# A change to a kernel

A Trainium2 kernel in raw Bass. Each change is traced through the code before it is run; then its result is given, and at the end why.

## The inputs

From the reference program:

~~~python
kernel_name = 'mk_hybrid_d1_jaxref_r8_9e6b59'
~~~

The reference program's inputs, by name, type and shape:

~~~text
L0_attn_a_x: float32 [8, 256, 256]
L0_attn_a_w_qkv: float32 [256, 768]
L0_attn_a_w_out: float32 [256, 256]
L0_attn_a_q_gain: float32 [16]
L0_attn_b_key: float32 [2, 256, 256]
L0_attn_b_value: float32 [2, 256, 256]
L0_attn_b_Wqkv: float32 [768, 256]
L0_attn_b_Wproj: float32 [256, 256]
L0_attn_b_bproj: float32 [256]
L0_ffn_router_w: float32 [256, 64]
L0_ffn_router_bias: float32 [64]
L0_ffn_wg: float32 [64, 256, 64]
L0_ffn_wu: float32 [64, 256, 64]
L0_ffn_wd: float32 [64, 64, 256]
L0_ffn_swg: float32 [2, 256, 256]
L0_ffn_swu: float32 [2, 256, 256]
L0_ffn_swd: float32 [2, 256, 256]
~~~

## The kernel

This version passes the check below. Parts that the changes do not touch are left out, as marked.

~~~python
from contextlib import ExitStack
import numpy as np
import concourse.bass as bass
from concourse import mybir
F32 = mybir.dt.float32
BF16 = mybir.dt.bfloat16
I32 = mybir.dt.int32
U32 = mybir.dt.uint32
ALU = mybir.AluOpType
ACT = mybir.ActivationFunctionType
AX = mybir.AxisListType
P = 128
B, S, D = 8, 256, 256
NT = B * S // P
TB = S // P
GT = 4
GROUPS = NT // GT
KC = D // P
H, HD = 16, 16
VW = 32
E, FF, K = 64, 64, 4
# ... lines 22 to 28 left out
EPS_LN, EPS_UNIT = 1e-5, 1e-6
# ... lines 30 to 36 left out
class Signal:
    def __init__(self, sem, per_run):
        self.sem, self.per_run = sem, per_run
# ... lines 40 to 56 stand in the diff
            return ctx.enter_context(nc.sbuf_tensor(name, shape, dt))
        def signal(name, per_run=0):
            return Signal(ctx.enter_context(nc.semaphore(name)), per_run)
        X = sb("X", [P, NT, D])
        stats = sb("stats", [P, NT, 6])
        mv = sb("mv", [P, NT, 2])
        ve = sb("ve", [P, NT])
        rstd = sb("rstd", [P, NT])
# ... lines 65 to 70 left out
        mhalf = sb("mhalf", [P, NT])
        xn = sb("xn", [P, TB, D])
        xt = sb("xt", [P, KC, S])
        ident = sb("ident", [P, P])
        cb = sb("cb", [P, 5 * P], BF16)
        identb, mask_s, mask_t, ltri, onesb = (cb[:, i * P:(i + 1) * P] for i in range(5))
# ... lines 77 to 86 stand in the diff
        wqk = [w[:, 0:1024].rearrange("p (c n) -> p c n", c=KC) for w in weights]
        wv = [w[:, 1024:1536].rearrange("p (c n) -> p c n", c=KC) for w in weights]
        wo = [w[:, 1536:2048].rearrange("p (c n) -> p c n", c=KC) for w in weights]
        bproj = sb("bproj", [P, D])
# ... lines 91 to 97 left out
        swd = sb("swd", [P, SC, D])
        oh = sb("oh", [P, NT, K, E], BF16)
# ... lines 100 to 102 left out
        big = sb("big", [P, 2 * NT * D])
        v_all = big[:, 0:NT * D].rearrange("p (i h d) -> p i h d", i=NT, h=H)
# ... lines 105 to 110 left out
        cload = arena[:, 0:5 * P]
        gu_slot = [arena[:, 2048 * i:2048 * i + 2048] for i in range(4)] + [weights[0][:, :]]
        down_slot = [arena[:, 8192 + 1024 * i:9216 + 1024 * i] for i in range(4)] + [tables[:, :]]
# ... lines 114 to 118 left out
        xpair = [big[:, 512 * i:512 * i + 512].rearrange("p (t d) -> p t d", t=2) for i in range(XRING)]
        gring = [spill[:, D * i:D * (i + 1)] for i in range(12)] + [tables[:, D * i:D * (i + 1)] for i in range(GRING - 12)]
# ... lines 121 to 131 stand in the diff
        ot = [tmp[:, 7168 + 256 * i:7424 + 256 * i] for i in range(2)]
        yrow = tmp[:, 7680:8192]
# ... lines 134 to 157 left out
        tiles = [tmp[:, 1792:1856], tmp[:, 1856:1920]]
# ... lines 159 to 177 left out
        zero = sb("zero", [P, D])
        ps = [ctx.enter_context(nc.psum_tensor(f"ps{i}", [P, 512], F32)) for i in range(8)]
        cload_in = signal("cload_in")
        consts_in, later_in, x_in = signal("consts_in"), signal("later_in"), [signal(f"x_in{q}") for q in range(4)]
# ... lines 182 to 194 stand in the diff
        vb_ready, vpad = signal("vb_ready", 8), signal("vpad", 1)
        s1_done, mx_ready, mT_done = signal("s1_done", 128), signal("mx_ready", 128), signal("mT_done", 16)
# ... lines 197 to 209 left out
        cum_ready, rp_ready = signal("cum_ready", GROUPS), signal("rp_ready", NT - GT)
        slot_ready, tef_ready, teT_done, te_ready = signal("slot_ready", 4), signal("tef_ready", 1), signal("teT_done", 1), signal("te_ready", 1)
        zeroed, scattered = signal("zeroed"), signal("scattered", 16 * NT * K)
# ... lines 213 to 220 left out
        y_zeroed = signal("y_zeroed")
        g_in = [signal(f"g_in{i}", 16 * NT * K // GRING) for i in range(GRING)]
# ... lines 223 to 230 stand in the diff
        for r in range(2):
            CONSTS += [(wqk[r], f"wqk{r}"), (wv[r], f"wv{r}"), (wo[r], f"wo{r}")]
        LATER = 16 * (len(CONSTS) - len(FIRST) - 1 + 6)
# ... lines 234 to 237 left out
        epsu = sb("epsu", [P, 1])[:, :]
        bias_added, stat_a = signal("bias_added"), signal("stat_a", 2 * B)
        yT1_done, yt1_ready, op1_done, x1_added = (signal(n) for n in ("yT1_done", "yt1_ready", "op1_done", "x1_added"))
        stat_b, settled = signal("stat_b"), signal("settled")
# ... lines 242 to 246 left out
        def barrier(e, name):
            barriers[name] = barriers.get(name, 0) + 1
            e.drain().then_inc(phase_end.sem, 1)
            e.wait_ge(phase_end.sem, 3 * barriers[name])
# ... lines 251 to 265 left out
                    e.dma_start(dn[FF * half:FF * half + FF, :, a, :], down[half, a]).then_inc(fixed_in[i].sem, 16)
        def score_bank(n):
# ... lines 268 to 280 stand in the diff
                             zero[:, :].rearrange("p (a d) -> p a d", a=1).broadcast_to([P, n, D])).then_inc(zeroed.sem, 16)
            for part in range(3):
                for half in range(2):
                    sp.dma_start(hot[KR + 8 * part:KR + 8 * part + 8, 8 * half:8 * half + 8], t["ident"][0:8, 0:8]).then_inc(later_in.sem, 16)
            sp.wait_ge(setup_done.sem, 2)
            for r in range(2):
                def store_parts(b):
                    sp.wait_ge(*p3_ready(r, b + 1))
                    dst = parts[b].rearrange("s q n -> (s q) n").rearrange("(d k h) n -> h d k n", d=HD, h=8)
                    for h8 in range(8):
                        sp.dma_start(dst[h8], pt[b % 2][HD * h8:HD * h8 + HD].rearrange("p s (c n) -> p (s c) n", c=4)
                                     ).then_inc(parts_stored[b % 2].sem, 16)
                def load_stack(b):
                    for side, dst in ((0, qs[b % 3]), (1, ks[b % 3])):
                        for n, term in enumerate(TERMS):
                            src = parts[b].rearrange("s q n -> (s q) n").rearrange("(d k h) n -> k d h n", d=HD, h=H)[term[side] * 2 + side]
# ... lines 297 to 331 left out
                if r == 0:
                    for b in range(B):
                        n = NTILE // B
                        sp.dma_start(yd.rearrange("(p a) d -> p a d", a=NTILE)[64:, b * n:b * n + n, :],
                                     zero[64:, :].rearrange("p (a d) -> p a d", a=1).broadcast_to([64, n, D])).then_inc(y_zeroed.sem, 16)
# ... lines 337 to 342 left out
            for i in range(0, NT, TB):
                sp.wait_ge(*g_used(1, (i + TB) * K))
                sp.dma_start(out_tiles[:, i:i + TB, :], X[:, i:i + TB, :]).then_inc(stored.sem, 16)
            sp.wait_ge(stored.sem, 16 * NT // TB)
        @block.gpsimd
# ... lines 348 to 360 stand in the diff
                    pool.tensor_copy(ks[i][KR:KM, :, :], hot[KR:KM, :].rearrange("p (h o) -> p h o", o=1).broadcast_to([KM - KR, H, S])
                                     ).then_inc(hot_ready.sem, 1)
# ... lines 363 to 365 left out
                else:
                    pool.wait_ge(*g_used(0, NT * K))
# ... lines 368 to 370 left out
                pool.wait_ge(*v_out(r, 8))
                pool.wait_ge(*p3_ready(r, B))
# ... lines 373 to 389 left out
                for s in range(B + 1):
# ... lines 391 to 396 left out
                    if s < B and r == 1:
                        xb = X[:, s * TB:s * TB + TB, :]
                        pool.wait_ge(*neg_spread(r, 2 * s + 1))
                        pool.tensor_tensor(xb, xb, bproj[:, :].rearrange("p (a d) -> p a d", a=1).broadcast_to([P, TB, D]),
                                           ALU.add).then_inc(bias_added.sem, 1)
                        pool.wait_ge(bias_added.sem, s + 1)
                    if s == 0:
                        for i in range(2):
# ... lines 405 to 412 stand in the diff
                pool.wait_ge(zeroed.sem, 16 * B)
                pool.wait_ge(*rn_ready(r, GT))
                pool.wait_ge(*rp_ready(r, NT - GT))
                for i in range(NT):
                    if i % 4 == 0:
                        pool.wait_ge(*slot_ready(r, i // 4 + 1))
                    for k in range(K):
                        pool.indirect_dma_start(xd[:, :], bass.IndirectOffsetOnAxis(ap=slot[:, i, k:k + 1], axis=0),
# ... lines 421 to 457 left out
        def _(pe):
# ... lines 459 to 468 left out
            def late_out(run, b):
                pe.wait_ge(*sg_ready(run, 2 * b + 2))
                pe.wait_ge(*sx_added(run, b))
                for tt in range(TB):
                    for ch in range(SC):
                        mm = pe.matmul(ps[6][:, tt * D:(tt + 1) * D], late_g[b - EARLY][:, ch, tt * P:(tt + 1) * P],
# ... lines 475 to 481 stand in the diff
                        pe.wait_ge(*xt_ready(r, s))
                        for tt in range(TB):
                            for c in range(KC):
# ... lines 485 to 530 stand in the diff
                    late_out(0, EARLY)
                    for b in range(B + 1):
                        project_step(b, b % 2, [b < B, b >= 1])
# ... lines 534 to 537 left out
                barrier(pe, "pe")
# ... lines 539 to 541 left out
                def scores(b, h):
# ... lines 543 to 547 left out
                    for tt in range(TB):
                        keys = (tt + 1) * P if causal(r) else S
                        at = tt * P if causal(r) else tt * S
# ... lines 551 to 612 left out
                for s in range(B + 2):
                    first, second, third = s < B, 1 <= s <= B, s >= 2
# ... lines 615 to 669 left out
                def logits(g):
# ... lines 671 to 674 left out
                    for a in range(GT):
                        at = a * E
# ... lines 677 to 680 left out
                def ranks(g):
# ... lines 682 to 684 left out
                    for a in range(GT):
                        at = ps[6][:, a * E:(a + 1) * E]
# ... lines 687 to 784 left out
        def _(act):
            def copy(dst, src):
                return act.activation(dst, src, ACT.Copy)
            act.wait_ge(x_in[3].sem, 16)
            for dst, name in CONSTS:
                if name not in FIRST:
                    act.dma_start(dst, t[name][:, 2048:] if name == "cload" else t[name]).then_inc((cload_in if name == "cload" else later_in).sem, 16)
            act.wait_ge(setup_done.sem, 3)
            def late_tanh(run, b, half):
                act.wait_ge(*gu_done(run, 2 * b + half + 1))
# ... lines 795 to 804 stand in the diff
                        act.wait_ge(*xT_done(r, s))
# ... lines 806 to 857 stand in the diff
                    for b in range(B + 1):
                        project_step(b, b % 2, [b < B, b >= 1])
                        if b < 2:
                            late_tanh(0, EARLY + 1, b)
                barrier(act, "act")
                def take_turned(b):
                    act.wait_ge(yT_done.sem, b + 1)
                    act.wait_ge(op_done.sem, b)
                    copy(yt, ps[6][:, :]).then_inc(yt_ready.sem, 1)
                def take_maxima(b, q):
                    act.wait_ge(*mT_done(r, b * 2 + q + 1))
                    act.wait_ge(*neg_spread(r, b * 2 + q - 1))
                    copy(negmax[KR:KM, q, :], ps[7][KR:KM, 0:S]).then_inc(neg_out.sem, 1)
# ... lines 871 to 880 left out
                for s in range(B + 2):
                    first, second, third = s < B, 1 <= s <= B, s >= 2
# ... lines 883 to 904 left out
                def exponents(g):
                    act.wait_ge(*nmx_ready(r, g + 1))
                    for a in range(GT):
                        at = a * E
# ... lines 909 to 957 left out
                if r == 1:
                    barrier(act, "act")
# ... lines 960 to 962 left out
        @block.vector
        def _(dve):
# ... lines 965 to 993 stand in the diff
                    dve.wait_ge(*g_in[i * TB * K + m](run, 16 * (b // 2 + 1) if isinstance(b, int) else (b - i + 2) * 8))
                    if k:
                        dve.wait_ge(*g_used(run, b * TB * K + (m - 1)))
                        settle()
                    at = bass.ds(b * TB + tt, 1)
                    xr = X[:, at, :].rearrange("p a d -> p (a d)")
                    dve.scalar_tensor_tensor(out=xr, in0=gring[i * TB * K + m], scalar=comb[:, at, k:k + 1].rearrange("p a o -> p (a o)"),
                                             in1=xr, op0=ALU.mult, op1=ALU.add).then_inc(g_used.sem, 1)
            def batch_norm(b):
                dve.wait_ge(*g_used(0, (b + 1) * TB * K))
                settle()
                for tt in range(TB):
                    dve.bn_stats(bstats[:, tt, :], X[:, bass.ds(b * TB + tt, 1), :].rearrange("p a d -> p (a d)")).then_inc(bstat_done.sem, 1)
# ... lines 1007 to 1027 left out
            def split_last(b):
                dve.wait_ge(*p2_ready(1, b + 1))
                dve.tensor_tensor(pt[b % 2][:, 2, :], res, pt[b % 2][:, 1, :], ALU.subtract).then_inc(p3_ready.sem, 1)
            def late_gate(run, b, half):
                dve.wait_ge(*sth_ready(run, 2 * b + half + 1))
                dve.scalar_tensor_tensor(out=late_th[half], in0=late_th[half], scalar=1.0, in1=ps[4][:, :],
                                         op0=ALU.add, op1=ALU.mult).then_inc(sga_ready.sem, 1)
                dve.wait_ge(*sga_ready(run, 2 * b + half + 1))
                settle()
                dve.scalar_tensor_tensor(out=late_g[b - EARLY][:, 2 * half:2 * half + 2, :].rearrange("p c n -> p (c n)"),
                                         in0=late_th[half], scalar=0.5, in1=ps[5][:, :],
                                         op0=ALU.mult, op1=ALU.mult).then_inc(sg_ready.sem, 1)
            def late_add(run, b):
                dve.wait_ge(*sd_done(run, b + 1))
                xb = X[:, b * TB:b * TB + TB, :]
# ... lines 1043 to 1089 stand in the diff
                        if b < B:
                            combine(0, b, b % 2, range(0, 2))
                        if b == 0:
# ... lines 1093 to 1163 left out
                for s in range(B + 2):
                    first, second, third = s < B, 1 <= s <= B, s >= 2
# ... lines 1166 to 1179 left out
                if r == 1:
                    dve.wait_ge(bias_added.sem, B)
                    for b in range(B + 1):
                        if b < B:
                            dve.wait_ge(op1_done.sem, b + 1)
                            xb = X[:, b * TB:b * TB + TB, :]
                            dve.tensor_tensor(xb, xb, ps[6 + b % 2][:, :].rearrange("p (t d) -> p t d", t=TB), ALU.add).then_inc(x1_added.sem, 1)
                        if b >= 1:
                            dve.wait_ge(x1_added.sem, b)
                            for i in range((b - 1) * TB, b * TB):
                                dve.bn_stats(stats[:, i, :], X[:, i, :]).then_inc(stat_a.sem, 1)
                barrier(dve, "dve")
                dve.wait_ge(*stat_a(r, 2 * B))
                for i in range(NT):
# ... lines 1194 to 1200 stand in the diff
                dve.memset(tiles[1], 0.0).then_inc(cum0.sem, 1)
                dve.tensor_scalar(old_at, iot[:, :], float(P), None, ALU.mult).then_inc(cum0.sem, 1)
# ... lines 1203 to 1307 left out
                def shared_gate(s):
                    for half in range(2):
                        lo, hi = half * 512, (half + 1) * 512
                        dve.wait_ge(*sth_ready(r, s * 2 + half + 1))
                        dve.scalar_tensor_tensor(out=sth[:, lo:hi], in0=sth[:, lo:hi], scalar=1.0, in1=ps[half][:, :],
                                                 op0=ALU.add, op1=ALU.mult).then_inc(sga_ready.sem, 1)
# ... lines 1314 to 1316 left out
                        dve.scalar_tensor_tensor(out=sg[s % 2][:, 2 * half:2 * half + 2, :].rearrange("p c n -> p (c n)"),
                                                 in0=sth[:, lo:hi], scalar=0.5, in1=ps[2 + half][:, :],
                                                 op0=ALU.mult, op1=ALU.mult).then_inc(sg_ready.sem, 1)
                def add_shared(s):
# ... lines 1321 to 1327 stand in the diff
                pick(0)
                place(0)
# ... lines 1330 to 1333 left out
                dve.wait_ge(*rp_ready(r, NT - GT))
# ... lines 1335 to 1394 left out
def constants():
    eye = np.eye(P, dtype=np.float32)
    cload = np.zeros((P, 2048 + 5 * P), np.float32)
    sel = cload[:, 0:2048].reshape(P, H, P)
    for part in range(3):
# ... lines 1400 to 1404 left out
    half = HD // 2
    rotm = np.zeros((P, P), np.float32)
# ... lines 1407 to 1410 left out
    cs = np.stack([np.cos(theta), np.sin(theta)]).astype(np.float32)
    cs = np.ascontiguousarray(cs[:, :, np.arange(P) % half].transpose(2, 0, 1))
    headsum = np.zeros((P, 32), np.float32)
    headsum[np.arange(P), np.arange(P) // HD] = 1.0
    headsel = np.zeros((P, 2 * KC, P), np.float32)
    for c in range(2 * KC):
        headsel[32 * c + np.arange(P) // HD, c, np.arange(P)] = 1.0
    return dict(cload=cload, ident=eye, rotm=rotm, cs=cs, headsum=headsum, headsel=headsel,
                iot=np.tile(np.arange(E, dtype=np.float32), (P, 1)), jcol=np.arange(P, dtype=np.float32)[:, None])
# ... lines 1420 to 1441 left out
def kernel(**inputs):
# ... lines 1443 to 1448 left out
    t["parts"] = nc.dram_tensor("parts", (B, 3, 2 * D, S), BF16, kind="Internal").ap()
# ... lines 1450 to 1454 left out
~~~

## The check

Each version is built for the chip and then run in the instruction-level simulator with its race detector on. The run must end, and the outputs must be finite and agree with the reference within bounds. A version can fail by a data race, a semaphore race, a deadlock, NaN or inf, wrong values, a read of memory that it has not written, or a refusal by the build. The simulator fills memory that was never written with NaN and refuses most reads of bytes that still belong to an earlier tile. The race detector takes semaphore waits and drains, with what follows from them, as order. Queue order serves between TensorE's matmuls and transposes, except in the row-tile case below; on another engine it does not order a compute instruction's write after an earlier compute instruction's read, whatever the distance. It also counts as data races, when nothing orders them, two engines on one PSUM bank and 32-partition quadrant, reads included; two matmuls from different row tiles of one tiling mode into one bank and quadrant; and two Pool instructions in which different Q7 cores both read or both write the same 16 partitions, the cores being counted from each operand's start partition. A wait on an engine's compute instruction covers its earlier compute instructions. Most reads of SBUF or PSUM bytes last written under another tensor's name are refused, padding included.

## Change 1, to the kernel above

~~~diff
--- before.py
+++ after.py
@@ -40,17 +40,6 @@
     def __call__(self, run, count):
         value = count + run * self.per_run
         return self.sem, (max(value, 0) if isinstance(value, int) else value)
-def pipeline(eng, items, depth, unroll, step):
-    first = 2 * depth
-    loops = (items - first) // unroll
-    flags = lambda s: [0 <= s - d < items for d in range(depth + 1)]
-    for s in range(first):
-        step(s, s % unroll, flags(s))
-    with eng.Fori(0, loops) as i:
-        for j in range(unroll):
-            step(i * unroll + (first + j), (first + j) % unroll, [True] * (depth + 1))
-    for s in range(first + loops * unroll, items + depth):
-        step(s, s % unroll, flags(s))
 def build(nc, t):
     with ExitStack() as ctx:
         def sb(name, shape, dt=F32):
@@ -77,10 +66,7 @@
         hot = sb("hot", [P, H])
         mparts = sb("mparts", [P, 2, TB, 24], BF16)
         negmax = sb("negmax", [P, 2, S], BF16)
-        rotm = sb("rotm", [P, P])
-        headsum = sb("headsum", [P, 32])
         tables = sb("tables", [P, 1024])
-        headsel = tables[:, 0:512].rearrange("p (c n) -> p c n", c=2 * KC)
         cs = tables[:, 512:1024].rearrange("p (a n) -> p a n", a=2)
         gain = sb("gain", [P, KC])
         weights = [sb(f"weights{r}", [P, 2048]) for r in range(2)]
@@ -121,11 +107,12 @@
         tmp = sb("tmp", [P, 8800])
         qr = [tmp[:, 0:1024], tmp[:, 1024:2048]]
         sq = tmp[:, 2048:3072]
-        nrm = tmp[:, 3072:3328]
-        rinv = tmp[:, 3328:3584]
-        qf = [tmp[:, 3584:4608], tmp[:, 4608:5632]]
+        ss, nrm, rinv = (tmp[:, 3072 + 64 * k:3136 + 64 * k] for k in range(3))
+        turned = [tmp[:, 3584:4096], tmp[:, 4096:4608]]
+        xts = [xt[:, :, :], tmp[:, 4608:5120].rearrange("p (c n) -> p c n", c=KC)]
         res = tmp[:, 5632:6656]
-        rt = tmp[:, 6656:7168]
+        cos4, sin4 = tmp[:, 7168:7680], tmp[:, 7680:8192]
+        xa = big[:, NT * D:].rearrange("p (i d) -> p i d", i=NT)
         pt = [arena[:, 8192 + 1536 * i:9728 + 1536 * i].bitcast(BF16).rearrange("p (s n) -> p s n", s=3) for i in range(2)]
         prob = [tmp[:, 512 * i:512 * i + 512] for i in range(8)]
         vb = [tmp[:, 4096 + 1024 * i:5120 + 1024 * i].rearrange("p (t h w) -> p t h w", t=TB, h=H) for i in range(3)]
@@ -182,13 +169,13 @@
         cast_done, setup_done = signal("cast_done"), signal("setup_done")
         phase_end = signal("phase_end")
         stat_done = signal("stat_done")
-        ve_ready, rstd_ready = signal("ve_ready", 2), signal("rstd_ready", 4)
+        ve_ready, rstd_ready = signal("ve_ready", 5), signal("rstd_ready", 6)
         xn_ready, xT_done, xt_ready = signal("xn_ready", 16), signal("xT_done", 8), signal("xt_ready", 8)
-        qk_done, qk_raw = signal("qk_done", 16), signal("qk_raw", 16)
+        qk_done, qk_raw = signal("qk_done", 16), signal("qk_raw")
         v_done, v_out = signal("v_done", 8), signal("v_out", 8)
         sq_ready, ss_done, nrm_ready = signal("sq_ready"), signal("ss_done"), signal("nrm_ready")
-        rinv_ready, spread_done, qn_ready, rot_done = signal("rinv_ready"), signal("spread_done"), signal("qn_ready"), signal("rot_done")
-        rope_ready, qf_ready = signal("rope_ready"), signal("qf_ready")
+        rinv_ready, table_done, qn_ready, turn_done = signal("rinv_ready"), signal("table_done"), signal("qn_ready"), signal("turn_done")
+        rope_ready, table_ready = signal("rope_ready"), signal("table_ready")
         p1_ready, res_ready, p2_ready, p3_ready = (signal(n, 8) for n in ("p1_ready", "res_ready", "p2_ready", "p3_ready"))
         parts_stored = [signal(f"parts_stored{i}", 16 * 8 * B // 2) for i in range(2)]
         stack_in = [signal(f"stack_in{i}", 16 * len(TERMS) * 2 * (3 if i < 2 else 2)) for i in range(3)]
@@ -223,8 +210,8 @@
         g_used = signal("g_used", NT * K)
         bstat_done, baggr_done = signal("bstat_done"), signal("baggr_done")
         bve_ready, bsd_ready, brstd_ready, stored = signal("bve_ready"), signal("bsd_ready"), signal("brstd_ready"), signal("stored")
-        FIRST = ("ident", "rotm", "headsum", "headsel", "cs", "gain", "wqk0", "wv0")
-        CONSTS = [(cload, "cload"), (ident[:, :], "ident"), (rotm[:, :], "rotm"), (headsum[:, :], "headsum"), (headsel, "headsel"),
+        FIRST = ("ident", "cs", "gain", "wqk0", "wv0")
+        CONSTS = [(cload, "cload"), (ident[:, :], "ident"),
                   (cs, "cs"), (gain[:, :], "gain"), (bproj[:, :], "bproj"), (rw[:, :, :], "rw"),
                   (rb[:, :], "rb"), (iot[:, :], "iot"), (jcol[:, :], "jcol"), (swg[:, :, :], "swg"),
                   (swu[:, :, :], "swu"), (swd[:, :, :], "swd")]
@@ -268,13 +255,18 @@
             return ps[(0, 1, 5)[n % 3]]
         def causal(r):
             return r == 0
+        def raw_bank(b, tt):
+            return ps[((1, 2), (4, 6))[b % 2][tt]]
         @block.sync
         def _(sp):
-            for q in range(4):
+            def load_x(q):
                 sp.dma_start(X[:, q * NT // 4:(q + 1) * NT // 4, :], x_tiles[:, q * NT // 4:(q + 1) * NT // 4, :]).then_inc(x_in[q].sem, 16)
+            load_x(0)
             for dst, name in CONSTS:
                 if name in FIRST:
                     sp.dma_start(dst, t[name]).then_inc(consts_in.sem, 16)
+            for q in range(1, 4):
+                load_x(q)
             def clear_tiles(b):
                 n = NTILE // B
                 sp.dma_start(xd.rearrange("(p a) d -> p a d", a=NTILE)[:, bass.ds(b * n, n), :],
@@ -348,13 +340,20 @@
         def _(pool):
             pool.memset(mhalf[:, :], -0.5).then_inc(vpad.sem, 1)
             pool.wait_ge(vpad.sem, 1)
-            def rsqrt_variance(run, n):
-                pool.wait_ge(*ve_ready(run, n))
+            def rsqrt_variance(run):
+                pool.wait_ge(*ve_ready(run, 5 if run == 0 else 1))
                 for tiles in (slice(0, GT), slice(GT, NT)):
                     pool.tensor_tensor(rstd[:, tiles], ve[:, tiles], mhalf[:, tiles], ALU.pow).then_inc(rstd_ready.sem, 1)
             for r in range(2):
                 if r == 0:
-                    rsqrt_variance(r, 1)
+                    for q in range(4):
+                        tiles = slice(4 * q, 4 * q + 4)
+                        pool.wait_ge(*ve_ready(r, q + 1))
+                        pool.tensor_tensor(rstd[:, tiles], ve[:, tiles], mhalf[:, tiles], ALU.pow).then_inc(rstd_ready.sem, 1)
+                        pool.wait_ge(*rstd_ready(r, q + 1))
+                        for i in range(4 * q, 4 * q + 4):
+                            pool.tensor_scalar(xa[:, i, :], X[:, i, :], mv[:, i, 0:1], rstd[:, i:i + 1],
+                                               ALU.subtract, ALU.mult).then_inc(xn_ready.sem, 1)
                     pool.wait_ge(cload_in.sem, 16)
                     pool.tensor_copy(cb[:, :], cload).then_inc(cast_done.sem, 1)
                 def mark_heads(i):
@@ -405,8 +404,8 @@
                             pool.wait_ge(*parts_stored[i](r, 128 * B // 2))
                         mark_heads(2)
                 pool.wait_ge(*neg_spread(r, 2 * B))
-                rsqrt_variance(r, 2 - r)
-                pool.wait_ge(*rstd_ready(r, 2 * (2 - r)))
+                rsqrt_variance(r)
+                pool.wait_ge(*rstd_ready(r, 6 if r == 0 else 2))
                 for i in range(GT, NT):
                     pool.tensor_scalar(xn_all[:, i, :], X[:, i, :], mv[:, i, 0:1], rstd[:, i:i + 1],
                                        ALU.subtract, ALU.mult).then_inc(rp_ready.sem, 1)
@@ -475,7 +474,40 @@
                                        swd[:, ch, :], start=(ch == 0), stop=(ch == SC - 1))
                 mm.then_inc(sd_done.sem, 1)
             for r in range(2):
-                barrier(pe, "pe")
+                if r == 1:
+                    barrier(pe, "pe")
+                def turn_x(b):
+                    pe.wait_ge(*xn_ready(r, b * 2 + 2))
+                    pe.wait_ge(*xt_ready(r, b))
+                    for tt in range(TB):
+                        for c in range(KC):
+                            mm = pe.transpose(ps[0][:, c * S + tt * P:c * S + tt * P + P],
+                                              xa[:, b * TB + tt, c * P:(c + 1) * P], ident[:, :])
+                    mm.then_inc(xT_done.sem, 1)
+                def rows_qk(b):
+                    pe.wait_ge(*xt_ready(r, b + 1))
+                    pe.wait_ge(qn_ready.sem, 2 * max(b - 1, 0))
+                    for tt in range(TB):
+                        for c in range(KC):
+                            mm = pe.matmul(raw_bank(b, tt)[:, :], xts[b % 2][:, c, tt * P:(tt + 1) * P], wqk[r][:, c, :],
+                                           start=(c == 0), stop=(c == KC - 1))
+                        mm.then_inc(qk_done.sem, 1)
+                def rows_v(b):
+                    pe.wait_ge(*v_out(r, b))
+                    for tt in range(TB):
+                        for c in range(KC):
+                            mm = pe.matmul(ps[3][:, tt * D:(tt + 1) * D], xts[b % 2][:, c, tt * P:(tt + 1) * P],
+                                           wv[r][:, c, :], start=(c == 0), stop=(c == KC - 1))
+                    mm.then_inc(v_done.sem, 1)
+                def turn_qk(b):
+                    pe.wait_ge(rope_ready.sem, 4 * (b + 1))
+                    pe.wait_ge(*res_ready(r, b))
+                    for side in range(2):
+                        for c in range(KC):
+                            for tt in range(TB):
+                                at = tt * 512 + side * D + c * P
+                                mm = pe.transpose(ps[5 + 2 * side][:, c * S + tt * P:c * S + tt * P + P], qr[b % 2][:, at:at + P], ident[:, :])
+                    mm.then_inc(turn_done.sem, 1)
                 def project_step(s, i, has):
                     if has[0]:
                         pe.wait_ge(*xn_ready(r, s * 2 + 2))
@@ -485,46 +517,38 @@
                                 mm = pe.transpose(ps[0][:, c * S + tt * P:c * S + tt * P + P],
                                                   xn[:, tt, c * P:(c + 1) * P], ident[:, :])
                         mm.then_inc(xT_done.sem, 1)
-                    if has[1] and r == 0:
-                        pe.wait_ge(sq_ready.sem, s)
-                        pe.wait_ge(nrm_ready.sem, s - 1)
-                        for c in range(2 * KC):
-                            mm = pe.matmul(ps[4][32 * c:32 * c + 32, 0:S], headsum[:, :], sq[:, c * S:(c + 1) * S],
-                                           start=True, stop=True)
-                        mm.then_inc(ss_done.sem, 1)
-                    if has[0]:
                         pe.wait_ge(*xt_ready(r, s + 1))
                         for side in range(2):
-                            pe.wait_ge(*qk_raw(r, s * 2))
+                            pe.wait_ge(qk_raw.sem, s * 2)
                             for j in range(2):
                                 col = side * D + j * P
                                 for c in range(KC):
                                     mm = pe.matmul(ps[1 + side][:, j * S:(j + 1) * S], wqk[r][:, c, col:col + P],
                                                    xt[:, c, :], start=(c == 0), stop=(c == KC - 1))
                             mm.then_inc(qk_done.sem, 1)
-                    if has[1] and r == 0:
-                        pe.wait_ge(rinv_ready.sem, s)
-                        pe.wait_ge(qn_ready.sem, (s - 1) * 3)
-                        for c in range(2 * KC):
-                            mm = pe.matmul(ps[5 + c // 2 * 2][:, c % 2 * S:c % 2 * S + S], headsel[:, c, :], rinv,
-                                           start=True, stop=True)
-                        mm.then_inc(spread_done.sem, 1)
-                    if has[0]:
                         pe.wait_ge(*v_out(r, s))
                         for tt in range(TB):
                             for c in range(KC):
                                 mm = pe.matmul(ps[3][:, tt * D:(tt + 1) * D], xt[:, c, tt * P:(tt + 1) * P],
                                                wv[r][:, c, :], start=(c == 0), stop=(c == KC - 1))
                         mm.then_inc(v_done.sem, 1)
-                    if has[1] and r == 0:
-                        pe.wait_ge(qn_ready.sem, s * 3)
-                        pe.wait_ge(rope_ready.sem, (s - 1) * 2)
-                        for side in range(2):
-                            mm = pe.matmul(ps[6][:, side * S:(side + 1) * S], rotm[:, :],
-                                           qf[1 - i][:, side * 512:side * 512 + S], start=True, stop=True)
-                        mm.then_inc(rot_done.sem, 1)
                 if r == 0:
-                    pipeline(pe, B, 2, 2, project_step)
+                    for a in range(2):
+                        for tt in range(TB):
+                            at = (a * TB + tt) * P
+                            mm = pe.transpose(ps[4][:, at:at + P], cs[:, a, tt * P:(tt + 1) * P], ident[:, :])
+                    mm.then_inc(table_done.sem, 1)
+                    turn_x(0)
+                    for s in range(B + 1):
+                        if s + 1 < B:
+                            turn_x(s + 1)
+                        if s == 1:
+                            pe.wait_ge(table_ready.sem, 6)
+                        if s < B:
+                            rows_qk(s)
+                            rows_v(s)
+                        if s >= 1:
+                            turn_qk(s - 1)
                 else:
                     late_in(0, EARLY, 0)
                     late_in(0, EARLY, 1)
@@ -795,10 +819,32 @@
                 act.wait_ge(*sg_ready(run, 2 * b + half - 1))
                 act.activation(late_th[half], ps[4][:, :], ACT.Tanh, scale=0.5).then_inc(sth_ready.sem, 1)
             for r in range(2):
-                barrier(act, "act")
+                if r == 1:
+                    barrier(act, "act")
+                def keep_x(b):
+                    act.wait_ge(*xT_done(r, b + 1))
+                    act.wait_ge(*v_done(r, max(b - 1, 0)))
+                    copy(xts[b % 2].rearrange("p c n -> p (c n)"), ps[0][:, :]).then_inc(xt_ready.sem, 1)
+                def square(b, tt):
+                    act.wait_ge(*qk_done(r, 2 * b + tt + 1))
+                    act.wait_ge(ss_done.sem, b)
+                    act.activation(sq[:, 512 * tt:512 * tt + 512], raw_bank(b, tt)[:, :], ACT.Square).then_inc(sq_ready.sem, 1)
+                def norms(b):
+                    act.wait_ge(ss_done.sem, b + 1)
+                    act.wait_ge(rinv_ready.sem, b)
+                    act.activation(nrm, ss, ACT.Sqrt, bias=epsu).then_inc(nrm_ready.sem, 1)
+                def gained_part(b):
+                    k = b % 2
+                    act.wait_ge(turn_done.sem, b + 1)
+                    act.wait_ge(*parts_stored[k](r, (b - k) * 64))
+                    for c in range(KC):
+                        act.activation(pt[k][:, 0, c * S:(c + 1) * S], ps[5][:, c * S:(c + 1) * S], ACT.Copy, scale=gain[:, c:c + 1])
+                    copy(pt[k][:, 0, 512:1024], ps[7][:, :]).then_inc(p1_ready.sem, 1)
+                def keep_v(b):
+                    act.wait_ge(*v_done(r, b + 1))
+                    copy(v_all[:, b * TB:b * TB + TB, :, :].rearrange("p t h d -> p (t h d)"), ps[3][:, :]).then_inc(v_out.sem, 1)
                 def project_step(s, i, has):
-                    last = 2 - r
-                    if has[0] and r == 1:
+                    if has[0]:
                         act.wait_ge(bve_ready.sem, s + 1)
                         act.activation(bsd[:, :], bve[:, :], ACT.Sqrt).then_inc(bsd_ready.sem, 1)
                         act.wait_ge(brstd_ready.sem, 2 * (s + 1))
@@ -806,52 +852,44 @@
                         for tt in range(TB):
                             act.activation(xn[:, tt, :], X[:, s * TB + tt, :], ACT.Identity, bias=bshift[:, tt:tt + 1],
                                            scale=brstd[:, tt:tt + 1]).then_inc(xn_ready.sem, 1)
-                    if has[0]:
                         act.wait_ge(*xT_done(r, s + 1))
                         act.wait_ge(*v_done(r, s))
                         copy(xt[:, :, :].rearrange("p c n -> p (c n)"), ps[0][:, :]).then_inc(xt_ready.sem, 1)
-                    if has[last] and r == 1:
+                    if has[1]:
                         second_part(s - 1, 1 - i)
-                    if has[1] and r == 0:
-                        act.wait_ge(rinv_ready.sem, s - 1)
-                        act.wait_ge(ss_done.sem, s)
-                        act.activation(nrm, ps[4][:, 0:S], ACT.Sqrt, bias=epsu).then_inc(nrm_ready.sem, 1)
-                    if has[last]:
-                        n = s - last
-                        k = i if r == 0 else 1 - i
-                    if has[last] and r == 0:
-                        act.wait_ge(qf_ready.sem, n + 1)
-                        first_part(n, k, qf[k])
-                    for side in range(2):
-                        if has[0]:
-                            if side == 0 and r == 0:
-                                act.wait_ge(qn_ready.sem, before(s, 3))
-                            elif side == 0:
-                                act.wait_ge(*res_ready(r, before(s, 1)))
+                    if has[0]:
+                        for side in range(2):
+                            if side == 0:
+                                act.wait_ge(*res_ready(r, max(s - 1, 0)))
                             act.wait_ge(*qk_done(r, s * 2 + side + 1))
                             act.activation(qr[i][:, side * 512:(side + 1) * 512], ps[1 + side][:, :], ACT.Copy,
-                                           scale=HD ** -0.5 if r == 1 and side == 0 else 1.0).then_inc(qk_raw.sem, 1)
-                        if has[last] and side == 0 and r == 0:
-                            second_part(n, k)
-                    if has[0]:
-                        act.wait_ge(*qk_raw(r, s * 2 + 2))
-                        if r == 0:
-                            act.wait_ge(ss_done.sem, s)
-                            act.activation(sq, qr[i], ACT.Square).then_inc(sq_ready.sem, 1)
-                        else:
-                            first_part(s, i, qr[i])
-                        act.wait_ge(*v_done(r, s + 1))
-                        copy(v_all[:, bass.ds(s * TB, TB), :, :].rearrange("p t h d -> p (t h d)"), ps[3][:, :]).then_inc(v_out.sem, 1)
+                                           scale=HD ** -0.5 if side == 0 else 1.0).then_inc(qk_raw.sem, 1)
+                        act.wait_ge(qk_raw.sem, s * 2 + 2)
+                        first_part(s, i, qr[i])
+                        keep_v(s)
                 def first_part(n, k, src):
                     act.wait_ge(*parts_stored[k](r, (n - (k if not isinstance(n, int) else n % 2)) * 64))
                     copy(pt[k][:, 0, :], src).then_inc(p1_ready.sem, 1)
                 def second_part(n, k):
                     act.wait_ge(*res_ready(r, n + 1))
                     copy(pt[k][:, 1, :], res).then_inc(p2_ready.sem, 1)
-                def before(n, per):
-                    return max((n - 1) * per, 0) if isinstance(n, int) else (n - 1) * per
                 if r == 0:
-                    pipeline(act, B, 2, 2, project_step)
+                    act.wait_ge(consts_in.sem, 16 * len(FIRST))
+                    keep_x(0)
+                    for s in range(B + 2):
+                        if s >= 2:
+                            gained_part(s - 2)
+                        if 1 <= s <= B:
+                            norms(s - 1)
+                        if s + 1 < B:
+                            keep_x(s + 1)
+                        if s < B:
+                            square(s, 0)
+                        if s >= 2:
+                            second_part(s - 2, s % 2)
+                        if s < B:
+                            square(s, 1)
+                            keep_v(s)
                 else:
                     late_tanh(0, EARLY, 0)
                     late_tanh(0, EARLY, 1)
@@ -965,29 +1003,21 @@
             dve.memset(zero[:, :], 0.0).then_inc(setup_done.sem, 1)
             dve.memset(spill[:, :], 0.0).then_inc(setup_done.sem, 1)
             dve.memset(epsu, EPS_UNIT).then_inc(setup_done.sem, 1)
-            for i in range(NT):
-                if i % (NT // 4) == 0:
-                    dve.wait_ge(x_in[i // (NT // 4)].sem, 16)
-                dve.bn_stats(stats[:, i, :], X[:, i, :]).then_inc(stat_b.sem, 1)
-            dve.wait_ge(stat_b.sem, NT)
-            for i in range(NT):
-                dve.bn_aggr(mv[:, i, :], stats[:, i, :]).then_inc(stat_done.sem, 1)
-            dve.wait_ge(stat_done.sem, NT)
-            dve.wait_ge(consts_in.sem, 16 * len(FIRST))
+            for q in range(4):
+                dve.wait_ge(x_in[q].sem, 16)
+                quarter = range(4 * q, 4 * q + 4)
+                for i in quarter:
+                    dve.bn_stats(stats[:, i, :], X[:, i, :]).then_inc(stat_b.sem, 1)
+                dve.wait_ge(stat_b.sem, 4 * q + 4)
+                for i in quarter:
+                    dve.bn_aggr(mv[:, i, :], stats[:, i, :]).then_inc(stat_done.sem, 1)
+                dve.wait_ge(stat_done.sem, 4 * q + 4)
+                dve.tensor_scalar(ve[:, 4 * q:4 * q + 4], mv[:, 4 * q:4 * q + 4, 1], EPS_LN, None, ALU.add).then_inc(ve_ready.sem, 1)
             stat_at = NT
             def settle():
                 dve.sem_inc(settled.sem, 1)
-            def make_rstd(r, n):
+            def make_rstd():
                 dve.tensor_scalar(ve[:, :], mv[:, :, 1], EPS_LN, None, ALU.add).then_inc(ve_ready.sem, 1)
-            def wait_rstd(r, n, b):
-                if isinstance(b, int) and b < 2:
-                    dve.wait_ge(*rstd_ready(r, 2 * n - 1 + b))
-            def normalise(b, done):
-                for tt in range(TB):
-                    at = bass.ds(b * TB + tt, 1)
-                    dve.tensor_scalar(xn[:, tt, :], X[:, at, :].rearrange("p a d -> p (a d)"),
-                                      mv[:, at, 0:1].rearrange("p a o -> p (a o)"), rstd[:, at],
-                                      ALU.subtract, ALU.mult).then_inc(done.sem, 1)
             def combine(run, b, i, terms=range(TB * K)):
                 for m in terms:
                     k, tt = m // TB, m % TB
@@ -1043,47 +1073,70 @@
                 dve.tensor_tensor(xb, xb, ps[6][:, :].rearrange("p (t d) -> p t d", t=TB), ALU.add).then_inc(sx_added.sem, 1)
                 dve.wait_ge(*sx_added(run, b + 1))
             for r in range(2):
-                barrier(dve, "dve")
+                if r == 1:
+                    barrier(dve, "dve")
+                def rope_tables():
+                    dve.wait_ge(consts_in.sem, 16 * len(FIRST))
+                    dve.wait_ge(table_done.sem, 1)
+                    for tt in range(TB):
+                        dve.tensor_copy(cos4[:, tt * 2 * P:tt * 2 * P + 2 * P].rearrange("p (s n) -> p s n", s=2),
+                                        ps[4][:, tt * P:tt * P + P].rearrange("p (s n) -> p s n", s=1).broadcast_to([P, 2, P])).then_inc(table_ready.sem, 1)
+                        for half in range(2):
+                            dst = sin4[:, tt * 2 * P:tt * 2 * P + 2 * P].rearrange("p (s h w) -> p s h w", s=2, w=HD)[:, :, :, 8 * half:8 * half + 8]
+                            at = (TB + tt) * P
+                            src = ps[4][:, at:at + P].rearrange("p (s h w) -> p s h w", s=1, w=HD)[:, :, :, 8 * half:8 * half + 8]
+                            dve.tensor_scalar(dst, src.broadcast_to([P, 2, 8, 8]), 2.0 * half - 1.0, None, ALU.mult).then_inc(table_ready.sem, 1)
+                    dve.wait_ge(table_ready.sem, 6)
+                def head_sums(b):
+                    dve.wait_ge(sq_ready.sem, 2 * b + 2)
+                    dve.tensor_reduce(ss, sq.rearrange("p (a w) -> p a w", w=HD), AX.X, ALU.add).then_inc(ss_done.sem, 1)
+                def remainder(b):
+                    part = pt[b % 2][:, 0, :]
+                    dve.wait_ge(*p1_ready(r, b + 1))
+                    dve.wait_ge(*p2_ready(r, b))
+                    dve.wait_ge(*p3_ready(r, b))
+                    for c in range(KC):
+                        dve.scalar_tensor_tensor(out=res[:, c * S:(c + 1) * S], in0=ps[5][:, c * S:(c + 1) * S], scalar=gain[:, c:c + 1],
+                                                 in1=part[:, c * S:(c + 1) * S], op0=ALU.mult, op1=ALU.subtract)
+                    dve.tensor_tensor(res[:, 512:1024], ps[7][:, :], part[:, 512:1024], ALU.subtract).then_inc(res_ready.sem, 1)
+                def last_part(b):
+                    dve.wait_ge(*p2_ready(r, b + 1))
+                    dve.tensor_tensor(pt[b % 2][:, 2, :], res, pt[b % 2][:, 1, :], ALU.subtract).then_inc(p3_ready.sem, 1)
+                def unit_rows(b):
+                    q = qr[b % 2]
+                    dve.wait_ge(nrm_ready.sem, b + 1)
+                    dve.reciprocal(rinv, nrm).then_inc(rinv_ready.sem, 1)
+                    dve.wait_ge(rinv_ready.sem, b + 1)
+                    dve.wait_ge(turn_done.sem, max(b - 1, 0))
+                    for tt in range(TB):
+                        dve.tensor_tensor(q[:, tt * 512:tt * 512 + 512].rearrange("p (h w) -> p h w", w=HD),
+                                          raw_bank(b, tt)[:, :].rearrange("p (h w) -> p h w", w=HD),
+                                          rinv[:, 32 * tt:32 * tt + 32].rearrange("p (h o) -> p h o", o=1).broadcast_to([P, 32, HD]),
+                                          ALU.mult).then_inc(qn_ready.sem, 1)
+                    dve.wait_ge(qn_ready.sem, 2 * b + 2)
+                    rows = q.rearrange("p (a n) -> p a n", a=4)[:, :, 0:P]
+                    pairs = q.rearrange("p (a h g w) -> p a h g w", a=4, g=2, w=8)
+                    dve.tensor_tensor(turned[0].rearrange("p (a n) -> p a n", a=4), rows, cos4.rearrange("p (a n) -> p a n", a=4),
+                                      ALU.mult).then_inc(rope_ready.sem, 1)
+                    for half in range(2):
+                        dve.tensor_tensor(turned[1].rearrange("p (a h g w) -> p a h g w", a=4, g=2, w=8)[:, :, :, half, :],
+                                          pairs[:, :, 0:8, 1 - half, :],
+                                          sin4.rearrange("p (a h g w) -> p a h g w", a=4, g=2, w=8)[:, :, :, half, :],
+                                          ALU.mult).then_inc(rope_ready.sem, 1)
+                    dve.wait_ge(rope_ready.sem, 4 * b + 3)
+                    dve.tensor_tensor(rows, turned[0].rearrange("p (a n) -> p a n", a=4), turned[1].rearrange("p (a n) -> p a n", a=4),
+                                      ALU.add).then_inc(rope_ready.sem, 1)
                 if r == 0:
-                    make_rstd(r, 1)
-                def project_step(s, i, has):
-                    if has[0]:
-                        dve.wait_ge(*xT_done(r, s))
-                        wait_rstd(r, 1, s)
-                        normalise(s, xn_ready)
-                    if has[2]:
-                        roped = qf[i].rearrange("p (a n) -> p a n", a=2)[:, :, 0:S]
-                        cos = cs[:, 0:1, :].broadcast_to([P, 2, S])
-                        sin = cs[:, 1:2, :].broadcast_to([P, 2, S])
-                        rt2 = rt.rearrange("p (a n) -> p a n", a=2)
-                        dve.wait_ge(rot_done.sem, s - 1)
-                        dve.tensor_tensor(rt2, ps[6][:, :].rearrange("p (a n) -> p a n", a=2), sin, ALU.mult).then_inc(rope_ready.sem, 1)
-                        dve.tensor_tensor(roped, roped, cos, ALU.mult).then_inc(rope_ready.sem, 1)
-                        dve.wait_ge(rope_ready.sem, (s - 1) * 2)
-                        dve.tensor_tensor(roped, roped, rt2, ALU.add).then_inc(qf_ready.sem, 1)
-                    if has[1]:
-                        dve.wait_ge(nrm_ready.sem, s)
-                        dve.wait_ge(spread_done.sem, s - 1)
-                        dve.reciprocal(rinv, nrm).then_inc(rinv_ready.sem, 1)
-                    if has[2]:
-                        n = s - 2
-                        src, part = qf[i], pt[i]
-                        dve.wait_ge(*p1_ready(r, n + 1))
-                        dve.wait_ge(*p2_ready(r, n))
-                        dve.wait_ge(*p3_ready(r, n))
-                        dve.tensor_tensor(res, src, part[:, 0, :], ALU.subtract).then_inc(res_ready.sem, 1)
-                        dve.wait_ge(*p2_ready(r, n + 1))
-                        dve.tensor_tensor(part[:, 2, :], res, part[:, 1, :], ALU.subtract).then_inc(p3_ready.sem, 1)
-                    if has[1]:
-                        raw, q = qr[1 - i], qf[1 - i]
-                        dve.wait_ge(spread_done.sem, s)
-                        for c in range(KC):
-                            dve.scalar_tensor_tensor(out=q[:, c * S:(c + 1) * S], in0=raw[:, c * S:(c + 1) * S],
-                                                     scalar=gain[:, c:c + 1], in1=ps[5][:, c * S:(c + 1) * S],
-                                                     op0=ALU.mult, op1=ALU.mult).then_inc(qn_ready.sem, 1)
-                        dve.tensor_tensor(q[:, 512:1024], raw[:, 512:1024], ps[7][:, :], ALU.mult).then_inc(qn_ready.sem, 1)
-                if r == 0:
-                    pipeline(dve, B, 2, 2, project_step)
+                    rope_tables()
+                    for s in range(1, B + 2):
+                        if s <= B:
+                            head_sums(s - 1)
+                        if s >= 2:
+                            remainder(s - 2)
+                        if s <= B:
+                            unit_rows(s - 1)
+                        if s >= 2:
+                            last_part(s - 2)
                 else:
                     late_gate(0, EARLY, 0)
                     for b in range(B + 1):
@@ -1194,7 +1247,7 @@
                     dve.bn_aggr(mv[:, i, :], stats[:, i, :]).then_inc(stat_done.sem, 1)
                 stat_at += NT
                 dve.wait_ge(stat_done.sem, stat_at)
-                make_rstd(r, 2 - r)
+                make_rstd()
                 dve.memset(cum[0], 0.0).then_inc(cum0.sem, 1)
                 dve.memset(one64, 1.0).then_inc(cum0.sem, 1)
                 dve.memset(limit, float(P)).then_inc(cum0.sem, 1)
@@ -1321,7 +1374,7 @@
                     dve.wait_ge(*sd_done(r, s + 1))
                     xb = X[:, s * TB:s * TB + TB, :]
                     dve.tensor_tensor(xb, xb, ps[4][:, :].rearrange("p (t d) -> p t d", t=TB), ALU.add).then_inc(sx_added.sem, 1)
-                dve.wait_ge(*rstd_ready(r, 2 * (2 - r) - 1))
+                dve.wait_ge(*rstd_ready(r, 5 if r == 0 else 1))
                 for i in range(GT):
                     dve.tensor_scalar(xn_all[:, i, :], X[:, i, :], mv[:, i, 0:1], rstd[:, i:i + 1],
                                       ALU.subtract, ALU.mult).then_inc(rn_ready.sem, 1)
~~~

### Trace

1. Hunks in order.
- `pipeline` goes, so the r=0 projection becomes plain Python steps.
- `rotm`, `headsum` and `headsel` go. `tables[:, 512:1024]` keeps `cs`.
- `tmp` is cut anew: `qr` 0:2048, `sq` 2048:3072, `ss/nrm/rinv` 3072:3264, `turned` 3584:4608, `xts[1]` 4608:5120, `res` 5632:6656, `cos4/sin4` 7168:8192. `xa` is big[4096:8192].
- Signals: `ve_ready` 5 per run, `rstd_ready` 6, `qk_raw` 0, plus `table_done`, `turn_done`, `table_ready`.
- FIRST has 5 names and CONSTS loses three. `raw_bank` gives banks (1,2) or (4,6). x quarter 0 loads before the constants.
- Pool normalises X into `xa`.
- PE, ACT and DVE lose the first r=0 barrier. New functions use banks 0-7. The r=1 `project_step` keeps its old work.
- DVE does statistics by quarter, rope tables, head sums and row-wise rope. The late rstd waits become 5 or 1.

2. Counts.
- `ve_ready`: run 0 gives 4 quarters plus one `make_rstd` = 5. Pool waits for 5, then in run 1 for 5+1 = 6.
- `rstd_ready`: 4+2 = 6. DVE waits for 5 (tiles 0:4), then 6+1 = 7 in run 1.
- `xn_ready`: Pool gives 16 in run 0, ACT 16 in run 1.
- `qk_done`: 2 x 8 = 16. `qk_raw` has no run-0 increment, so per_run 0 and `qk_raw.sem, s * 2` agree.
- LATER uses len(CONSTS) - len(FIRST): both fall by 3, so it is unchanged.
- The barrier target is `3 * barriers[name]`, and all three engines skip the same call. The counts hold.

3. Pool normalisation. `ve_ready(r, q + 1)` follows DVE's waits on `x_in[q]` and on `stat_done` 4q+4, so X and mv are written. `rstd_ready(r, q + 1)` orders the pow before its scalar read. The later DVE `mv`/`ve` writes and Pool `rstd` writes come after PE's `xn_ready(0,16)` and the phase-end barrier, or after `neg_spread` at 2B. `xa` and `v_all` are disjoint halves of big. Another name for the upper half may stand in lines 105 to 110, which are left out; no printed r=0 projection access touches that half except through `xa`.

4. Are the constants in SBUF before PE reads them? The old DVE wait on `consts_in` stood before the removed barrier. PE now starts with `pe.transpose(... cs ..., ident)` and no printed wait. ACT gains `act.wait_ge(consts_in.sem, 16 * len(FIRST))` and DVE has one in `rope_tables`. PE's opening lines 459 to 468 are left out, so whether they wait on `consts_in` is not settled. This remains a risk, not a finding.

5. Tables. cs[:, a, tt*128...] has features on partitions, and the transpose puts positions there at ps[4][(a*2+tt)*128]. `cos4` index tt*256+side*128+feature matches `rows`, whose four blocks are (tt, side). `sin4` takes 2*half-1 = -1 for w<8 and +1 for w>=8, against `1 - half` of the row: the usual rotation. The filling lines of `rotm` are left out. Frequencies use p % 8, so both halves share them. The views have three free dimensions at most, and each tensor_tensor has at most one PSUM input.
DVE waits for `table_done` 1 before reading ps[4]. PE next writes ps[4] in `rows_qk(1)`, after `table_ready` 6. Closed.

6. Does moving the gain behind rope change values? Before, gain multiplied feature rows and then rope mixed w with w±8. Now `gained_part` and `remainder` multiply after the turn. The two agree if gain is equal across the 16 features of a head. How `gain` is filled is left out (1420-1441). A [P, KC] column holding one factor per head would commute; nothing printed contradicts that. The k side has no gain in either version.

7. PSUM banks.
- Bank pair (1,2): `rows_qk(2)` waits for `qn_ready` 2, DVE's last read of batch 0. ACT's squares of batch 0 precede that through sq_ready, ss_done and nrm_ready. Pair (4,6) is the same for b=3 with 4.
- ACT reads tt=0 after `qk_done` 2b+1 while PE writes the other bank. DVE reads a pair only after `nrm_ready` b+1, hence after both squares.
- Bank 0: `turn_x(b)` waits for `xt_ready` b. Bank 3: `rows_v(b)` waits for `v_out` b.
- Banks 5 and 7: `turn_qk(b)` waits for `res_ready` b, which follows `p1_ready` b, so ACT and DVE are both done. ACT and DVE are kept apart by `p1_ready` b+1.
- The matmul groups in one bank close before the next opens, as the Trainium skill's PSUM page requires when each clears the bank's bits.

8. SBUF reuse.
- `xts[b%2]`: `keep_x(b)` waits for `v_done` b-1, which covers rows_qk and rows_v of b-2.
- `sq`: square(b) waits for `ss_done` b. `ss`: head_sums(b) comes after unit_rows(b-1) waited for nrm_ready b. `nrm`: waits for `rinv_ready` b.
- `rinv`: reciprocal(b) rewrites what DVE's products of b-1 read. DVE itself waited for `qn_ready` 2b, so this is ordered.
- `qr[b%2]`: the write waits for `turn_done` b-1, meaning turn_qk(b-2).
- `turned`: the previous add reads it with no direct wait after. DVE's wait on `rinv_ready` b+1 is on a later DVE instruction and covers that add. The add into `rows` waits for 4b+3, covering all three products.
- `res`: remainder(b) waits for p2_ready b and p3_ready b. Its first two operations carry no increment, but the third's `res_ready` covers them.
- `pt[k]`: (b-k)*64 gives 128 for b=2 or 3, one batch's 8 x 16. Batch 7: 384, three batches. Right.

9. Deadlock, first trips. ACT does keep_x(0), keep_x(1), square(0,0), square(0,1), keep_v(0). PE does turn_x(0), turn_x(1), rows_qk(0), rows_v(0). DVE finishes the tables, head_sums(0), then waits for nrm 1; ACT at s=1 does norms(0). PE at s=1: turn_x(2), rows_qk(1) after table_ready 6, rows_v(1) after v_out 1, turn_qk(0) after rope 4. ACT's keep_x(2) needs xT_done 3 and v_done 1: both come.
Middle, s=4: ACT gained_part(2) needs turn_done 3, given at PE s=3 after rope 12 and res_ready 2. norms(3) needs ss_done 4; DVE reaches head_sums(3) after last_part(1), p2_ready 2, given by ACT at s=3. second_part(2) needs res_ready 3 from remainder(2), which needs only p1_ready 3, already given.
Last: PE s=8 turn_qk(7) waits for rope 32 and res 7. DVE unit_rows(7) gives 32 and remainder(6) gives 7. ACT s=9 does gained_part(7) and second_part(7); DVE does remainder(7) and last_part(7). It drains.

10. Phase boundary. Pool writes on `vb` 4096:7168 follow `v_out(r, 8)` and `p3_ready(r, B)`. The first closes PE's reads of `xts[1]` in rows_v(7); the second closes `turned` and `res`. `qr` lies under `prob`, which is used past the barrier.

11. Layout. Row matmul: lhsT is 128 positions, rhs 512 columns (q then k), one bank. `turn_qk` sends tt*512+side*256+c*128 to bank 5 or 7 at c*256+tt*128, the old (c, n) order. `ss` is 1024/16 = 64 head sums, and rinv 32*tt matches. Activation with a [P,1] scale is allowed by the Trainium skill's ScalarE page. The r=1 `project_step` keeps its earlier waits, apart from those on `qk_raw`.

12. Weighing. No printed line yields a race, a cycle or a wrong index. The riskiest new access is `turned` being rewritten by the next batch, closed by `dve.wait_ge(rinv_ready.sem, b + 1)`. At least two points rest on unprinted lines: a `consts_in` wait in PE's preamble (otherwise a race on `ident`/`cs`) and a gain uniform within a head. The forecast is a pass.

Verdict before the run: it passes the check (chance of passing: 75 in 100).

### Result

The version passed the check. It also gave the right result on a Trainium2 chip.

## Why change 1 passed

A near version deadlocked:

~~~text
DeadlockException: Deadlock detected!
simulate(): machine quiescent with 42 timeline(s) still parked — deadlock:
  core 0 I-12063: parked on SemWait { wait: SyncWait { sync_type: semaphore, id: 117, ant_name: Some("qk_raw"), wait_mode: sem_ge_imm, wait_value: Some(16), wait_reg: None }, receive_overhead_ns: 29 }
  core 0 I-16911: parked on SemWait { wait: SyncWait { sync_type: semaphore, id: 116, ant_name: Some("qk_done"), wait_mode: sem_ge_imm, wait_value: Some(17), wait_reg: None }, receive_overhead_ns: 8 }
[cut]
~~~

From that version to this one:

~~~diff
--- before.py
+++ after.py
@@ -172,5 +172,5 @@
         ve_ready, rstd_ready = signal("ve_ready", 5), signal("rstd_ready", 6)
         xn_ready, xT_done, xt_ready = signal("xn_ready", 16), signal("xT_done", 8), signal("xt_ready", 8)
-        qk_done, qk_raw = signal("qk_done", 16), signal("qk_raw", 16)
+        qk_done, qk_raw = signal("qk_done", 16), signal("qk_raw")
         v_done, v_out = signal("v_done", 8), signal("v_out", 8)
         sq_ready, ss_done, nrm_ready = signal("sq_ready"), signal("ss_done"), signal("nrm_ready")
@@ -520,5 +520,5 @@
                         pe.wait_ge(*xt_ready(r, s + 1))
                         for side in range(2):
-                            pe.wait_ge(*qk_raw(r, s * 2))
+                            pe.wait_ge(qk_raw.sem, s * 2)
                             for j in range(2):
                                 col = side * D + j * P
@@ -865,5 +865,5 @@
                             act.activation(qr[i][:, side * 512:(side + 1) * 512], ps[1 + side][:, :], ACT.Copy,
                                            scale=HD ** -0.5 if side == 0 else 1.0).then_inc(qk_raw.sem, 1)
-                        act.wait_ge(*qk_raw(r, s * 2 + 2))
+                        act.wait_ge(qk_raw.sem, s * 2 + 2)
                         first_part(s, i, qr[i])
                         keep_v(s)
~~~

The easiest break is a counter whose increments in the first run have gone while its offset for the second stays. The change removes every r == 0 increment of `qk_raw`: rows now go through `square`, and DVE reads `raw_bank` directly. Only the r == 1 `project_step` still increments it, 2 x 8 = 16 times. `Signal.__call__` computes `count + run * self.per_run`, so the passing version declares `signal("qk_raw")` with per_run 0 and waits on the bare semaphore: `pe.wait_ge(qk_raw.sem, s * 2)` and `act.wait_ge(qk_raw.sem, s * 2 + 2)`. At s = 0 PE needs 0 and goes on.

The near version kept `signal("qk_raw", 16)` and `pe.wait_ge(*qk_raw(r, s * 2))`, which at r = 1, s = 0 asks for 16 while the counter is 0. I-12063, parked on `qk_raw` 16, is that PE wait. I-16911, parked on `qk_done` 17, is ACT's first `qk_done(r, s * 2 + side + 1)` with per_run 16, whose increment PE would give next. ACT can raise `qk_raw` only after it, so the cycle is closed. `qk_done` rightly keeps 16, since `rows_qk` gives 2 x 8 in run 0. The rule comes from the code; the message confirms it.

The trace in hindsight. The forecast was right. Step 2 decided it: it found no run-0 increment of `qk_raw` and matched per_run 0 to `qk_raw.sem, s * 2`; step 9 traced the r == 0 order to the end. One clause of step 9 is too narrow: `remainder(2)` needs not only `p1_ready` 3 but also `p2_ready` 2 and `p3_ready` 2, as step 8 says of `remainder(b)`; both are given at s = 3, so the conclusion stands. Step 12 ranked the rewrite of `turned` as riskiest, while the near version broke at the `qk_raw` count. Step 4 (`consts_in` before PE's first transpose), step 6 (gain equal within a head) and the upper half of `big` in step 3 rested on left-out lines. The pass settles for this check that constants are ordered and values agree within bounds; it does not show which left-out line orders the constants, nor that gain is uniform within a head for other inputs.

To carry over. When a change removes one run's increments of a semaphore whose waits add `run * per_run`, recount the increments of each run and check that the offset and every wait, on each engine, use the new number.
